# A change to a kernel

A Trainium2 kernel in Tile for eight cores. Each change is traced through the code before it is run; then its result is given, and at the end why.

## The inputs

From the reference program:

~~~python
kernel_name = 'mk_conv_preact_d2_conv_nchw256_cc35da'
~~~

The reference program's inputs, by name, type and shape, before any split over the cores:

~~~text
x: bfloat16 [8, 256, 64, 64]
L0_conv_w_qkv: bfloat16 [768, 256, 1, 1]
L0_conv_w_dw: bfloat16 [768, 1, 5, 5]
L0_conv_w_pw: bfloat16 [768, 8, 1, 1]
L0_conv_w_proj: bfloat16 [256, 512, 1, 1]
L1_conv_qkv_w: bfloat16 [768, 256]
L1_conv_out_w: bfloat16 [256, 256]
L1_conv_proj_lw: bfloat16 [64, 64]
L1_conv_proj_lb: bfloat16 [64]
~~~

## The kernel

This version passes the check below. Parts that the changes do not touch are left out, as marked.

~~~python
import concourse.bass as bass
import concourse.tile as tile
from concourse import mybir
from concourse.masks import make_identity
BF = mybir.dt.bfloat16
F32 = mybir.dt.float32
U32 = mybir.dt.uint32
AF = mybir.ActivationFunctionType
ALU = mybir.AluOpType
AX = mybir.AxisListType
PSUM = bass.MemoryType.PSUM
DRAM = bass.MemoryType.DRAM
class Evac:
    def __init__(self, nc, act_every=2):
        self.nc = nc
        self.load = [0.0, 0.0]
    def pick(self, cols):
        d = self.load[0] + cols / 0.96 + 130
        a = self.load[1] + cols / 1.2 + 200
        if d <= a:
            self.load[0] = d
            return 0
        self.load[1] = a
        return 1
    def add(self, eng, ns):
        self.load[eng] += ns
    def cols(self, ap):
        n = 1
        for s in ap.shape[1:]:
            n *= s
        return n
    def copy(self, out, in_):
        if self.pick(self.cols(in_)) == 0:
            self.nc.vector.tensor_copy(out, in_)
        else:
            self.nc.scalar.activation(out, in_, AF.Copy)
    def relu(self, out, in_):
        if self.pick(self.cols(in_)) == 0:
            self.nc.vector.tensor_scalar_max(out, in_, 0.0)
        else:
            self.nc.scalar.activation(out, in_, AF.Relu)
def bcast(ap, dims):
    return ap
def group_norm(nc, ev, pool, pspool, src, dst, gmat, tag):
    st = pool.tile([128, 2, 8, 6], F32, name=tag + "st")
    mv = pool.tile([128, 2, 2], F32, name=tag + "mv")
    for t in range(2):
        for k in range(8):
            nc.vector.bn_stats(st[:, t, k, :], src[:, t, k * 512:(k + 1) * 512])
        nc.vector.bn_aggr(mv[:, t, :], st[:, t, :, :].rearrange("p a b -> p (a b)"))
    return gn_finish(nc, pool, pspool, mv, gmat, tag)
def gn_finish(nc, pool, pspool, mv, gmat, tag):
    s = pool.tile([128, 2, 2], F32, name=tag + "s")
    nc.vector.tensor_copy(s[:, :, 0], mv[:, :, 0])
    nc.vector.tensor_tensor(s[:, :, 1], mv[:, :, 0], mv[:, :, 0], op=ALU.mult)
    nc.vector.tensor_tensor(s[:, :, 1], s[:, :, 1], mv[:, :, 1], op=ALU.add)
    gp = pspool.tile([128, 512], F32, name=tag + "gp", tag="mm")
    nc.tensor.matmul(gp[:, 0:4], gmat[:], s[:].rearrange("p a b -> p (a b)"), start=True, stop=True)
    g = pool.tile([128, 2, 2], F32, name=tag + "g")
    nc.vector.tensor_copy(g[:].rearrange("p a b -> p (a b)"), gp[:, 0:4])
    sc = pool.tile([128, 2], F32, name=tag + "sc")
    bi = pool.tile([128, 2], F32, name=tag + "bi")
    var = pool.tile([128, 2], F32, name=tag + "var")
    nc.vector.tensor_tensor(var[:], g[:, :, 0], g[:, :, 0], op=ALU.mult)
    nc.vector.tensor_tensor(var[:], g[:, :, 1], var[:], op=ALU.subtract)
    nc.vector.tensor_scalar(var[:], var[:], 1e-5, None, op0=ALU.add)
    nc.scalar.activation(var[:], var[:], AF.Ln)
    nc.scalar.activation(sc[:], var[:], AF.Exp, scale=-0.5)
    nc.vector.tensor_tensor(bi[:], g[:, :, 0], sc[:], op=ALU.mult)
    nc.vector.tensor_scalar(bi[:], bi[:], -1.0, None, op0=ALU.mult)
    return sc, bi
def load_wT(nc, ev, pool, pspool, ident, src_rows, nrow_tiles, ncol_tiles, dst, tag):
    for t in range(nrow_tiles):
        w = pool.tile([128, ncol_tiles * 128], BF, name=tag + "w", tag="wload", bufs=3)
        for po, n, ap in src_rows(t):
            nc.sync.dma_start(out=w[po:po + n, :], in_=ap)
        pt = pspool.tile([128, 4, 128], BF, name=tag + "pt", tag="mm")
        for c in range(ncol_tiles):
            nc.tensor.transpose(pt[:, c, :], w[:, c * 128:(c + 1) * 128], ident[:])
        ev.copy(dst[:, 0:ncol_tiles, t * 128:(t + 1) * 128], pt[:, 0:ncol_tiles, :])
PITCH = 16
ROWS = 68
PH = PITCH * ROWS
QP = 4 * PH
def stage_l0(tc, nc, ev, ins, cst, x, x1, gst):
    ident, identf, gmat = cst["ident"], cst["identf"], cst["gmat"]
    eps15 = cst["eps15"]
    mask8 = cst["mask8"]
    with (
        tc.tile_pool(name="l0w", bufs=1) as wp,
        tc.tile_pool(name="l0d", bufs=1, space=DRAM) as dp,
        tc.tile_pool(name="l0o", bufs=1) as op_,
    ):
        wqkvT = wp.tile([128, 2, 768], BF, name="wqkvT")
        wprojT = wp.tile([128, 4, 256], BF, name="wprojT")
        aggq = op_.tile([128, 8, 1024], BF, name="aggq")
        qr = op_.tile([128, 2, QP], BF, name="qr")
        a1 = op_.tile([128, 2, 256], BF, name="a1")
        irep8 = op_.tile([128, 128, 8], BF, name="irep8")
        nc.gpsimd.tensor_copy(irep8[:], ident[:].unsqueeze(2).to_broadcast([128, 128, 8]))
        with (
            tc.tile_pool(name="l0a", bufs=1) as ap_,
            tc.tile_pool(name="l0ps", bufs=6, space=PSUM) as ps,
            tc.tile_pool(name="l0kv", bufs=1, space=PSUM) as pkv,
        ):
            sc, bi = group_norm(nc, ev, ap_, ps, x, None, gmat, "g1")
            xn = ap_.tile([128, 2, 4096], BF, name="xn")
            for t in range(2):
                nc.vector.tensor_scalar(xn[:, t, :], x[:, t, :], sc[:, t:t + 1], bi[:, t:t + 1], op0=ALU.mult, op1=ALU.add)
            wq = ins["L0_conv_w_qkv"][:, :, 0, 0].rearrange("(h p j) c -> p h j c", p=3, j=8)
            def rows(t):
                p, hf = t // 2, t % 2
                return [(h * 8, 8, wq[p, hf * 16 + h, :, :]) for h in range(16)]
            wraw = ap_.tile([128, 6, 256], BF, name="wraw")
            nc.sync.dma_start(out=wraw[:], in_=ins["L0_conv_w_qkv"][:, :, 0, 0].rearrange("(t q) c -> q t c", q=128))
            for t in range(6):
                pt = ps.tile([128, 2, 128], BF, name="wpt", tag="mm")
# ... lines 118 to 120 left out
                while o < (t + 1) * 128:
                    h, r = divmod(o, 24)
                    part, j = divmod(r, 8)
                    if r == 0 and o + 24 <= (t + 1) * 128:
                        n = ((t + 1) * 128 - o) // 24
                        for pt_ in range(3):
# ... lines 127 to 135 left out
            wpraw = ap_.tile([128, 2, 512], BF, name="wpraw")
            nc.sync.dma_start(out=wpraw[:], in_=ins["L0_conv_w_proj"][:, :, 0, 0].rearrange("(t q) c -> q t c", q=128))
            for t in range(2):
                pt = ps.tile([128, 4, 128], BF, name="wppt", tag="mm")
# ... lines 140 to 142 left out
            dwt = ap_.tile([128, 6, 25], BF, name="dwt")
            pwt = ap_.tile([128, 6, 8], BF, name="pwt")
# ... lines 145 to 150 left out
            pwx = ap_.tile([128, 6, 2, 8], BF, name="pwx")
            for hh in range(2):
                nc.vector.tensor_scalar(pwx[:, :, hh, :], pwt[:], cst["parity"][:, hh:hh + 1], None, op0=ALU.mult)
            dwrep = ap_.tile([128, 48, 25], BF, name="dwrep")
            pwrep = ap_.tile([128, 48, 16], BF, name="pwrep")
            irep = ap_.tile([128, 8, 8, 16], BF, name="irep")
            nc.vector.tensor_copy(irep[:], ident[:].rearrange("p (s c) -> p s c", c=16).unsqueeze(2).to_broadcast([128, 8, 8, 16]))
            pwr = ap_.tile([128, 6, 8, 16], BF, name="pwr")
            nc.vector.tensor_copy(pwr[:], pwx[:].rearrange("p t a b -> p t (a b)").unsqueeze(2).to_broadcast([128, 6, 8, 16]))
            for t in range(6):
                pa = ps.tile([128, 512], F32, name="pa", tag="mm")
# ... lines 162 to 169 left out
            dall = ap_.tile([128, 240, 4], BF, name="dall")
            tmp = ap_.tile([128, 240, 4, 5], BF, name="dtmp", tag="win", bufs=2)
# ... lines 172 to 179 left out
            qstore = dp.tile([6, 128, QP], BF, name="qstore")
            kv1 = pkv.tile([128, 2, 129], F32, name="kv1")
            kv2 = pkv.tile([128, 2, 129], F32, name="kv2")
            order = [4, 2, 5, 3, 0, 1]
            kvbufs = [ap_.tile([128, 512 + 2], BF, name=f"k1_{i}") for i in range(4)]
# ... lines 185 to 187 left out
            akv = [ap_.tile([128, 8, 4, 257], BF, name=f"akv{i}", tag="akv", bufs=2) for i in range(2)]
            for b in akv:
                nc.gpsimd.memset(b[:, :, :, 256:257], 1.0)
            qpt = [ap_.tile([128, QP], BF, name=f"qp{i}") for i in range(2)]
            def zero_pads(q):
                v = q.rearrange("p (f h b) -> p f h b", f=4, b=PITCH)
                nc.gpsimd.memset(v[:, :, 0:2, :], 0.0)
                nc.gpsimd.memset(v[:, :, 66:68, :], 0.0)
            wins = {}
            cws = {}
            def proj_tile(idx):
                t = order[idx]
                q = qr[:, t, :] if t < 2 else qpt[idx % 2][:]
                if t < 2 or idx < 2:
                    zero_pads(q)
                v = q.rearrange("p (f h b) -> p f h b", f=4, b=PITCH)
                for ch in range(8):
                    pp = ps.tile([128, 512], F32, name="pp", tag="mm")
                    for c in range(2):
                        nc.tensor.matmul(pp[:], wqkvT[:, c, t * 128:(t + 1) * 128], xn[:, c, ch * 512:(ch + 1) * 512], start=(c == 0), stop=(c == 1))
                    ev.copy(v[:, :, 2 + ch * 8:10 + ch * 8, 0:16], pp[:].rearrange("p (h b f) -> p f h b", f=4, b=16))
                nc.sync.dma_start(out=qstore[t], in_=q)
                win = ap_.tile([128, 8, PH], BF, name="win", tag="win", bufs=2)
                for j in range(8):
                    ph = (j - 2) % 4
                    sh = (j - 2) // 4
                    src = qstore[t].rearrange("(s c) f -> c s f", c=16)
                    eng = nc.sync if j % 2 == 0 else nc.gpsimd
                    eng.dma_start(out=win[j * 16:(j + 1) * 16, :, :], in_=src[:, :, ph * PH + sh: ph * PH + PH + sh])
                wz = win[:].rearrange("p s (h b) -> p s h b", b=PITCH)
                nc.gpsimd.memset(wz[0:32, :, :, 0:1], 0.0)
                nc.gpsimd.memset(wz[96:128, :, :, 15:16], 0.0)
                wins[t] = win
                cw = ap_.tile([128, 8, 20, 16], BF, name="cw", tag="cw", bufs=2)
                nc.gpsimd.tensor_tensor(
                    cw[:],
                    dall_v[:, t * 8:(t + 1) * 8, :].unsqueeze(3).to_broadcast([128, 8, 20, 16]),
                    pwrep[:, t * 8:(t + 1) * 8, :].unsqueeze(2).to_broadcast([128, 8, 20, 16]), op=ALU.mult)
                cws[t] = cw
            def conv_kv(idx):
# ... lines 228 to 232 left out
                for m in range(8):
                    pc = ps.tile([128, 512], F32, name="pc", tag="mm")
# ... lines 235 to 245 left out
            def CONVW(win, s, r0):
                return win[:, s, r0 * 16:(r0 + 8) * 16]
            def kv2_acc(half):
                b = akv[half]
                for m in range(8):
                    for w in range(4):
                        nc.tensor.matmul(kv2[:, half, :], b[:, m, w, 0:128], b[:, m, w, 128:257],
                                         start=(m == 0 and w == 0 and half == 0), stop=(m == 7 and w == 3), skip_group_check=True)
            def conv_q(t):
                win, cw = wins[t], cws[t]
                wv = win[:].rearrange("p s (h b) -> p s h b", b=PITCH)
                for pr in range(4):
                    for nh in range(2):
                        pc = ps.tile([128, 512], F32, name="pq", tag="mm")
                        for dy in range(5):
                            for s2 in range(2):
                                s = pr * 2 + s2
                                r0 = nh * 32 + dy
                                nc.tensor.matmul(
                                    pc[s2 * 64:(s2 + 1) * 64, :],
                                    cw[:, s, dy * 4:(dy + 1) * 4, :].rearrange("p a b -> p (a b)"),
                                    wv[:, s, r0:r0 + 32, 0:16],
                                    start=(dy == 0), stop=(dy == 4))
                        ev.relu(aggq[:, t * 4 + pr, nh * 512:(nh + 1) * 512], pc[:])
            def kv1_tiles(lo, hi):
                for t in range(lo, hi):
                    pk = ps.tile([128, 512], F32, name="pk", tag="mm")
                    for c in range(2):
                        nc.tensor.matmul(pk[:], xn[:, c, t * 128:(t + 1) * 128], wqkvT[:, c, 256:768], start=(c == 0), stop=(c == 1))
                    b = kvbufs[t % 4]
                    ev.relu(b[:, 0:256], pk[:, 0:256])
                    ev.copy(b[:, 256:514].rearrange("p (a v) -> p a v", a=2)[:, :, 0:128], pk[:, 256:512].rearrange("p (a v) -> p a v", a=2))
                    for hf in range(2):
                        nc.tensor.matmul(kv1[:, hf, :], b[:, hf * 128:(hf + 1) * 128], b[:, 256 + hf * 129:256 + (hf + 1) * 129],
                                         start=(t == 0 and hf == 0), stop=(t == 31), skip_group_check=True)
            def fold(kv, hf, woff, tag):
                m1 = ap_.tile([128, 128], BF, name=tag + "m", tag="m1", bufs=2)
                nc.vector.tensor_tensor(m1[:], kv[:, hf, 0:128], mask8[:], op=ALU.mult)
                pt = ps.tile([128, 128], BF, name=tag + "t", tag="mm")
                nc.tensor.transpose(pt[:], m1[:], ident[:])
                m1T = ap_.tile([128, 128], BF, name=tag + "mT", tag="m1T", bufs=2)
                nc.vector.tensor_copy(m1T[:], pt[:])
                pa = ps.tile([128, 256], F32, name=tag + "a", tag="mm")
                nc.tensor.matmul(pa[:], m1T[:], wprojT[:, woff + hf, :], start=True, stop=True)
                return pa
            def branch1():
                ksc = ap_.tile([128, 2, 32], BF, name="ksc")
# ... lines 293 to 299 left out
                rc = ap_.tile([128, 2, 512], BF, name="rc1")
                for bk in range(2):
                    pd = ps.tile([128, 512], F32, name="pd1", tag="mm")
# ... lines 303 to 306 left out
                    ln = ap_.tile([128, 512], F32, name="ln1", tag="ln", bufs=1)
                    nc.scalar.activation(ln[:], pd[:], AF.Ln, bias=eps15[:])
                    nc.scalar.activation(rc[:, bk, :], ln[:], AF.Exp, scale=-1.0)
                for j in range(8):
                    for hf in range(2):
                        pr = ps.tile([128, 512], F32, name="pr1", tag="mm")
# ... lines 313 to 316 left out
            def branch2_w():
                a2 = ap_.tile([128, 2, 256], BF, name="a2")
                ks2 = ap_.tile([128, 2], BF, name="ks2")
                for hf in range(2):
                    ev.copy(a2[:, hf, :], fold(kv2, hf, 2, "f2")[:])
                    nc.vector.tensor_copy(ks2[:, hf:hf + 1], kv2[:, hf, 128:129])
                irep2 = ap_.tile([128, 4, 2, 4, 16], BF, name="irep2")
                for tt in range(4):
                    nc.gpsimd.tensor_copy(irep2[:, tt, :, :, :], ident[:, tt * 32:(tt + 1) * 32].rearrange("p (s o) -> p s o", s=2).unsqueeze(2).to_broadcast([128, 2, 4, 16]))
                a2r = ap_.tile([128, 8, 256], BF, name="a2r")
                pk = ps.tile([128, 8], F32, name="pk2", tag="mm")
                for t in range(0, 8, 2):
                    pa = ps.tile([128, 2, 256], F32, name="pa2", tag="mm")
                    for i in range(2):
                        l = irep2[:, (t + i) % 4, :, :, :].rearrange("p s w o -> p (s w o)")
                        nc.tensor.matmul(pa[:, i, :], l, a2[:, (t + i) // 4, :], start=True, stop=True)
                    ev.copy(a2r[:, t:t + 2, :], pa[:])
                for t in range(8):
                    l = irep2[:, t % 4, :, :, :].rearrange("p s w o -> p (s w o)")
                    nc.tensor.matmul(pk[:, t:t + 1], l, ks2[:, t // 4:t // 4 + 1], start=True, stop=True)
                kr = ap_.tile([128, 8], F32, name="kr")
                nc.vector.tensor_copy(kr[:], pk[:])
                for w in range(4):
                    nc.vector.tensor_scalar(a2z[:, w, :, :], a2r[:], cst["wmask"][:, w:w + 1], None, op0=ALU.mult)
                ksc2 = ap_.tile([128, 8, 32], BF, name="ksc2")
                nc.gpsimd.memset(ksc2[:], 0.0)
                for t in range(8):
                    nc.vector.tensor_scalar(ksc2[:, t, (t % 2) * 16:(t % 2 + 1) * 16], mask8[:, ::8], kr[:, t:t + 1], None, op0=ALU.mult)
                return ksc2
            def branch2_q(ksc2):
                rc = ap_.tile([128, 2, 512], BF, name="rc2")
                for nh in range(2):
                    pd = ps.tile([128, 512], F32, name="pd2", tag="mm")
                    for t in range(8):
                        c4 = t // 2
                        nc.tensor.matmul(pd[c4 * 32:(c4 + 1) * 32, :], ksc2[:, t, :], aggq[:, t, nh * 512:(nh + 1) * 512], start=(t % 2 == 0), stop=(t % 2 == 1), tile_position=(0, c4 * 32))
                    ln = ap_.tile([128, 512], F32, name="ln2", tag="ln", bufs=1)
                    nc.scalar.activation(ln[:], pd[:], AF.Ln, bias=eps15[:])
                    nc.scalar.activation(rc[:, nh, :], ln[:], AF.Exp, scale=-1.0)
                for nh in range(2):
                    for t in range(8):
                        pr = ps.tile([128, 512], F32, name="pr2", tag="mm")
                        nc.tensor.matmul(pr[:], irep8[:, t * 16:(t + 1) * 16, :].rearrange("p a b -> p (a b)"), rc[:, nh, :], start=True, stop=True)
                        q = aggq[:, t, nh * 512:(nh + 1) * 512]
                        nc.vector.tensor_tensor(q, q, pr[:], op=ALU.mult)
            def final():
                for nh in range(2):
                    for ph in range(4):
                        j = ph * 2 + nh
                        for mt in range(2):
                            pj = ps.tile([128, 512], F32, name="pj", tag="mm")
                            for k in range(2):
                                nc.tensor.matmul(pj[:], a1[:, k, mt * 128:(mt + 1) * 128], q1s[:, k, j * 512:(j + 1) * 512], start=(k == 0), stop=False)
                            for t in range(8):
                                nc.tensor.matmul(pj[:], a2z[:, ph, t, mt * 128:(mt + 1) * 128], aggq[:, t, nh * 512:(nh + 1) * 512], start=False, stop=(t == 7))
                            xv = x[:, mt, :].rearrange("p (h b f) -> p f h b", f=4, b=16)[:, ph, nh * 32:(nh + 1) * 32, :]
                            x1v = x1[:, mt, :].rearrange("p (h b f) -> p f h b", f=4, b=16)[:, ph, nh * 32:(nh + 1) * 32, :]
                            nc.vector.tensor_tensor(x1v, pj[:].rearrange("p (h b) -> p h b", b=16), xv, op=ALU.add)
                            nc.vector.bn_stats(gst["st"][:, mt, j, :], x1v)
                            nc.vector.tensor_reduce(gst["xbp"][:, mt, ph, nh * 32:(nh + 1) * 32], x1v, axis=AX.X, op=ALU.add)
            proj_tile(0)
# ... lines 378 to 389 left out
            a2z = ap_.tile([128, 4, 8, 256], BF, name="a2z", tag="akv", bufs=2)
            q1s = ap_.tile([128, 2, 4096], BF, name="q1s", tag="akv", bufs=2)
# ... lines 392 to 396 left out
            branch2_q(ksc2)
            final()
def make_consts(tc, nc, pool):
    c = {}
    ident = pool.tile([128, 128], BF, name="ident")
    make_identity(nc, ident[:])
    identf = pool.tile([128, 128], F32, name="identf")
    make_identity(nc, identf[:])
    c["ident"], c["identf"] = ident, identf
    eps15 = pool.tile([128, 1], F32, name="eps15")
    nc.vector.memset(eps15[:], 1e-15)
    c["eps15"] = eps15
    m8 = pool.tile([128, 128], F32, name="mask8")
    nc.gpsimd.memset(m8[:], 1.0)
    v = m8[:].rearrange("p (a e) -> p a e", e=8)
    nc.gpsimd.affine_select(v, v, pattern=[[-8, 16], [0, 8]], compare_op=ALU.is_ge, fill=0.0, base=0, channel_multiplier=1)
    nc.gpsimd.affine_select(v, v, pattern=[[8, 16], [0, 8]], compare_op=ALU.is_ge, fill=0.0, base=7, channel_multiplier=-1)
    c["mask8"] = m8
    g = pool.tile([128, 128], F32, name="gmat")
    nc.vector.tensor_scalar(g[:], m8[:], 0.125, None, op0=ALU.mult)
    c["gmat"] = g
    par = pool.tile([128, 2], F32, name="parity")
    with nc.allow_low_precision("0/1 sums"):
        nc.vector.tensor_reduce(par[:], m8[:].rearrange("p (a q e) -> p q a e", q=2, e=8)[:, :, :, 0:1].rearrange("p q a e -> p q (a e)"), axis=AX.X, op=ALU.add)
    c["parity"] = par
    tp = pool.tile([128, 4, 5], BF, name="toep")
    nc.gpsimd.memset(tp[:], 1.0)
    nc.gpsimd.affine_select(tp[:], tp[:], pattern=[[-16, 4], [-16, 5]], compare_op=ALU.is_ge, fill=0.0, base=0, channel_multiplier=1)
    nc.gpsimd.affine_select(tp[:], tp[:], pattern=[[16, 4], [16, 5]], compare_op=ALU.is_ge, fill=0.0, base=15, channel_multiplier=-1)
    c["toep"] = tp
    wm = pool.tile([128, 4], F32, name="wmask")
    nc.vector.tensor_reduce(wm[:], m8[:].rearrange("p (s w h e) -> p w s h e", s=2, w=4, e=8)[:, :, :, :, 0], axis=AX.XY, op=ALU.add)
    c["wmask"] = wm
    return c
# ... lines 431 to 434 left out
def stage_l1(tc, nc, ev, ins, cst, x1, emit_out, gst):
    ident, identf, gmat, iota64 = cst["ident"], cst["identf"], cst["gmat"], cst["iota64"]
    with tc.tile_pool(name="l1o", bufs=1) as op_:
        ksg = op_.tile([128, 64, 2, 64], BF, name="ksg")
        vsg = op_.tile([128, 2, 64, 64], BF, name="vsg")
        qc = op_.tile([128, 2, 4096], BF, name="qc")
        cq = op_.tile([128, 2, 4096], BF, name="cq")
        kq = op_.tile([128, 2, 64, 65], BF, name="kq")
        ohb = op_.tile([128, 2, 2, 64, 6], BF, name="ohb")
        nc.gpsimd.memset(ohb[:], 0.0)
        comp = op_.tile([128, 2, 64], BF, name="comp")
        wo2T = op_.tile([128, 2, 256], BF, name="wo2T")
        w2lT = op_.tile([128, 4, 256], BF, name="w2lT")
        bout = op_.tile([128, 2], F32, name="bout")
        ones = op_.tile([128, 64], BF, name="ones")
        nmT = op_.tile([128, 8, 128], BF, name="nmT")
        flag = op_.tile([1, 1], I32, name="flag")
        nc.gpsimd.memset(nmT[:], 0.0)
        nc.gpsimd.memset(ones[:], 1.0)
        def mm_chain():
            last = [False]
            def mm(*args, **kw):
                m = nc.tensor.matmul(*args, start=True, stop=True, **kw)
                if last[0]:
                    tc.keep_in_program_order(m)
                last[0] = True
            return mm
        def gather_k(g, kg, i, pg):
            mm = mm_chain()
            for kk in range(2):
                for h2 in range(2):
                    mm(pg[h2 * 64:(h2 + 1) * 64, kk * 192:(kk + 1) * 192].rearrange("p (a x) -> p a x", a=2), ksg[:, i * 2 + kk, h2, :],
                       ohb[:, h2, :, g * 16:(g + 1) * 16, :].rearrange("p a n t -> p a (n t)"))
            ev.copy(kg[:].rearrange("p a n t k -> p k (a n t)")[:, i * 2:i * 2 + 2, :], pg[:, 0:384].rearrange("p (k x) -> p k x", k=2))
        def gather_v(g, vg, i, pg):
            mm = mm_chain()
            h2, e0 = i % 2, (i // 2) * 4
            for ee in range(4):
                for tp in range(2):
                    mm(pg[tp * 64:(tp + 1) * 64, ee * 96:(ee + 1) * 96].rearrange("p (a n t) -> p a n t", a=2, n=16), vsg[:, h2, e0 + ee, :],
                       ohb[:, h2, :, g * 16:(g + 1) * 16, tp::2])
            ev.copy(vg[h2][:].rearrange("p a n t e -> p e (a n t)")[:, e0:e0 + 4, :], pg[:, 0:384].rearrange("p (e x) -> p e x", e=4))
        def scores_T(g, hp, n2, kg, p1):
            for h2 in range(2):
                for np_ in range(2):
                    n = g * 16 + np_ * 8 + n2
                    nc.tensor.matmul(p1[h2][np_ * 64:(np_ + 1) * 64, 0:384], qc[h2 * 64:(h2 + 1) * 64, hp, n * 64:(n + 1) * 64],
                                     kg[h2 * 64:(h2 + 1) * 64, hp, np_ * 8 + n2, :, :].rearrange("p t k -> p (t k)"), start=True, stop=True)
        kg = op_.tile([128, 2, 16, 6, 64], BF, name="kg")
        with (
            tc.tile_pool(name="l1a", bufs=1) as ap_,
            tc.tile_pool(name="l1d", bufs=1, space=DRAM) as dp,
            tc.tile_pool(name="l1ps", bufs=7, space=PSUM) as ps,
        ):
            mv2 = ap_.tile([128, 2, 2], F32, name="mv2")
            for t in range(2):
                nc.vector.bn_aggr(mv2[:, t, :], gst["st"][:, t, :, :].rearrange("p a b -> p (a b)"))
            sc, bi = gn_finish(nc, ap_, ps, mv2, gmat, "g2")
            xn = ap_.tile([128, 2, 4096], BF, name="xn2")
            for ch in range(8):
                for t in range(2):
                    o = slice(ch * 512, (ch + 1) * 512)
                    nc.vector.tensor_scalar(xn[:, t, o], x1[:, t, o], sc[:, t:t + 1], bi[:, t:t + 1], op0=ALU.mult, op1=ALU.add)
            kvbT = ap_.tile([128, 128, 65], BF, name="kvbT")
            xb = ap_.tile([128, 2, 64], F32, name="xb")
            nc.vector.tensor_reduce(xb[:], gst["xbp"][:].rearrange("p t f n -> p t n f"), axis=AX.X, op=ALU.add)
            nc.vector.tensor_scalar(xb[:], xb[:], 1.0 / 64.0, None, op0=ALU.mult)
            for t in range(2):
                nc.vector.tensor_scalar(xb[:, t, :], xb[:, t, :], sc[:, t:t + 1], bi[:, t:t + 1], op0=ALU.mult, op1=ALU.add)
            woT = ap_.tile([128, 4, 256], BF, name="woT")
            w2T = ap_.tile([128, 2, 768], BF, name="w2T")
            wraw = ap_.tile([128, 6, 256], BF, name="wraw2", tag="wtmp")
            nc.sync.dma_start(out=wraw[:], in_=ins["L1_conv_qkv_w"][:, :].rearrange("(t q) c -> q t c", q=128))
            for t in range(6):
                pt = ps.tile([128, 2, 128], BF, name="wpt2", tag="mm")
# ... lines 510 to 512 left out
            w2f = ap_.tile([128, 2, 512], F32, name="w2f", tag="wtmp")
            nc.gpsimd.tensor_copy(w2f[:], w2T[:, :, 0:512])
            wor = ap_.tile([128, 2, 4, 64], BF, name="wor")
            nc.sync.dma_start(out=wor[:], in_=ins["L1_conv_out_w"][:, :].rearrange("(t q) (h e) -> q t h e", q=128, e=64))
            wod = ap_.tile([128, 2, 4, 2, 64], BF, name="wod")
            for u in range(2):
                nc.gpsimd.tensor_copy(wod[:, :, :, u, :], wor[:])
            for t in range(2):
                pt = ps.tile([128, 4, 128], BF, name="wopt", tag="mm")
# ... lines 522 to 524 left out
                pt2 = ps.tile([128, 2, 128], BF, name="wopt2", tag="mm")
# ... lines 526 to 528 left out
            pl = ap_.tile([64, 2, 64], BF, name="pl")
            for u in range(2):
                nc.sync.dma_start(out=pl[:, u, :], in_=ins["L1_conv_proj_lw"][:, :])
            lb = ap_.tile([64, 1], BF, name="lb")
            nc.sync.dma_start(out=lb[:], in_=ins["L1_conv_proj_lb"][:].unsqueeze(1))
            for h2 in range(2):
                pw = ps.tile([128, 512], F32, name="pw2", tag="mm")
                nc.tensor.matmul(pw[:], pl[:].rearrange("p a b -> p (a b)"), woT[0:64, h2 * 2:h2 * 2 + 2, :].rearrange("p a b -> p (a b)"), start=True, stop=True)
                nc.scalar.copy(w2lT[:, h2 * 2:h2 * 2 + 2, :], pw[:].rearrange("p (a b) -> p a b", a=2))
            pb = ps.tile([128, 512], F32, name="pb2", tag="mm")
# ... lines 539 to 542 left out
            def topk():
                pq = ps.tile([128, 4, 64], F32, name="pqb", tag="mm")
# ... lines 545 to 548 left out
                qkb = ap_.tile([128, 4, 64], F32, name="qkb")
                nc.vector.tensor_copy(qkb[:], pq[:])
                yield
                scr = ap_.tile([64, 2, 2, 64], F32, name="scr")
                for h2 in range(2):
                    pss = ps.tile([128, 512], F32, name="pss", tag="mm")
# ... lines 555 to 558 left out
                mx8 = ap_.tile([64, 4, 8], F32, name="mx8")
                ix8 = ap_.tile([64, 4, 8], U32, name="ix8")
# ... lines 561 to 565 left out
                ixf = ap_.tile([64, 4, 8], F32, name="ixf")
                nc.vector.tensor_copy(ixf[:], ix8[:])
                oh = ap_.tile([64, 2, 6, 2, 64], BF, name="oh")
# ... lines 569 to 572 left out
                pt = ps.tile([128, 2, 6, 64], BF, name="poh", tag="mm")
# ... lines 574 to 581 left out
                cs = ap_.tile([128, 2, 64], F32, name="cs")
# ... lines 583 to 586 left out
            kvd = dp.tile([128, 2, 64, 65], BF, name="kvd")
            selq = ap_.tile([128, 16, 32], BF, name="selq")
# ... lines 589 to 592 left out
            red = ap_.tile([128, 2], F32, name="red")
            nc.gpsimd.memset(red[:], 0.0)
            kacc = ap_.tile([128, 32], F32, name="kacc")
            def tok_gen(mq):
                cks, v1s = {}, {}
                for st in range(16 + 2):
                    tp = st
                    if tp < 16:
                        def proj(name, o):
                            p = ps.tile([128, 8, 64], F32, name=name, tag="mm")
                            for i in range(2):
                                for c in range(2):
                                    t = tp * 2 + i
                                    nc.tensor.matmul(p[:, i * 4:(i + 1) * 4, :].rearrange("p a b -> p (a b)"), xn[:, c, t * 128:(t + 1) * 128], w2T[:, c, o:o + 256], start=(c == 0), stop=(c == 1))
                            return p
                        p1 = proj("p1", 256)
                        ck = ap_.tile([128, 8, 64], BF, name="ck", tag="ck", bufs=4)
                        if mq is None:
                            nc.scalar.activation(ck[:], p1[:], AF.Exp)
                        else:
                            mx = ap_.tile([128, 2, 8], F32, name="mx", tag="mx", bufs=2)
                            nc.vector.tensor_reduce(mx[:, 0, :], p1[:], axis=AX.X, op=ALU.max)
                            ks = ap_.tile([128, 8, 64], F32, name="ks", tag="wtmp")
# ... lines 616 to 622 left out
                        z = ap_.tile([128, 2, 8], F32, name="z", tag="z", bufs=3)
                        nc.vector.tensor_reduce(z[:, 0, :], ck[:], axis=AX.X, op=ALU.add)
                        nc.vector.reciprocal(z[:, 1, :], z[:, 0, :])
                        v1 = ap_.tile([128, 8, 65], BF, name="v1", tag="v1", bufs=4)
# ... lines 627 to 631 left out
                    if tp >= 0:
                        pkb = [ps.tile([128, 512], F32, name=f"pkb{b}", tag="mm") for b in range(2)]
# ... lines 634 to 641 left out
                        if tp % 4 == 0:
                            kvb = ap_.tile([128, 2, 16, 65], BF, name="kvb", tag="kvb", bufs=2)
# ... lines 644 to 654 left out
            def kvs_gen():
                for kp in range(32):
                    k0 = kp * 2
                    pk = ps.tile([128, 2, 2, 128], F32, name="pks", tag="mm")
# ... lines 659 to 663 left out
                    junk = ap_.tile([128, 256], BF, name="junk", tag="junk", bufs=2)
# ... lines 665 to 668 left out
            psq = ps.tile([128, 512], F32, name="psq", tag="psq", bufs=1)
            def q_proj(ch, hp):
                pq_ = ps.tile([128, 512], F32, name="pqc", tag="mm")
                for c in range(2):
                    nc.tensor.matmul(pq_[:], w2T[:, c, hp * 128:(hp + 1) * 128], xn[:, c, ch * 512:(ch + 1) * 512], start=(c == 0), stop=(c == 1), skip_group_check=True)
                return pq_
            def q_gen():
                for ch in range(8):
                    for hp in range(2):
                        pq_ = q_proj(ch, hp)
                        ev.copy(qc[:, hp, ch * 512:(ch + 1) * 512], pq_[:])
                        nc.scalar.activation(cq[:, hp, ch * 512:(ch + 1) * 512], pq_[:], AF.Exp)
                        ev.add(1, 520)
                        sq = ap_.tile([128, 512], BF, name="sq", tag="sq", bufs=2)
                        nc.gpsimd.tensor_tensor(sq[:], qc[:, hp, ch * 512:(ch + 1) * 512], qc[:, hp, ch * 512:(ch + 1) * 512], op=ALU.mult)
                        j = ch * 2 + hp
                        nc.tensor.matmul(psq[0:32, :], selq[:, j, :], sq[:], start=(j == 0), stop=(j == 15), skip_group_check=True)
                        yield
# ... lines 687 to 699 left out
            prd = ps.tile([128, 2, 128], F32, name="prd", tag="mm")
            for a in range(2):
                nc.tensor.matmul(prd[0:1, a, :], red[:, a:a + 1], identf[:], start=True, stop=True)
            rmx = ap_.tile([1, 2], F32, name="rmx")
            nc.vector.tensor_reduce(rmx[:], prd[0:1, :, :], axis=AX.X, op=ALU.max)
            unsafe = ap_.tile([1, 1], F32, name="unsafe")
            nc.vector.tensor_tensor(unsafe[:], rmx[:, 0:1], rmx[:, 1:2], op=ALU.mult)
            lim = ap_.tile([1, 2], F32, name="lim")
# ... lines 708 to 714 left out
            def comp_gen():
                for e0 in range(0, 65, 8):
                    ne = min(8, 65 - e0)
                    pcs = [ps.tile([128, 8, 64], F32, name=f"pcs{b}", tag="mm") for b in range(2)]
# ... lines 719 to 729 left out
            for i in range(32):
                gather_k(0, kg, i, ps.tile([128, 512], F32, name="pgk0", tag="mm"))
# ... lines 732 to 735 left out
            with tc.If(rv != 0):
                mq = ap_.tile([128, 128], BF, name="mq")
                mqT = ap_.tile([128, 128], BF, name="mqT")
                for _ in tok_gen(mq):
                    pass
                ptm = ps.tile([128, 128], BF, name="ptm", tag="mm")
# ... lines 742 to 754 left out
                for g in (3, 2, 1, 0):
                    for i in range(32):
                        gather_k(g, kg, i, ps.tile([128, 512], F32, name="pgf", tag="mm"))
                    for hp in range(2):
                        mxs = ap_.tile([128, 2, 64], F32, name="mxs", tag="mxs", bufs=1)
                        nc.gpsimd.memset(mxs[:], 0.0)
                        for n2 in range(8):
                            p1 = [ps.tile([128, 512], F32, name=f"p1m{h2}", tag="mm") for h2 in range(2)]
# ... lines 763 to 765 left out
                        mxb = ap_.tile([128, 128], BF, name="mxb", tag="mxb", bufs=1)
                        nc.vector.tensor_scalar(mxb[:], mxs[:].rearrange("p a b -> p (a b)"), -1.0, None, op0=ALU.mult)
                        pm = ps.tile([128, 128], BF, name="pm", tag="mm")
                        nc.tensor.transpose(pm[:], mxb[:], ident[:])
                        nc.vector.tensor_copy(nmT[:, g * 2 + hp, :], pm[:])
        with (
            tc.tile_pool(name="l1m", bufs=1) as mp,
            tc.tile_pool(name="l1mps", bufs=8, space=PSUM) as ps,
        ):
            def T1(name):
                return ps.tile([128, 512], F32, name=name, tag="t")
            kgt, vgt, ptt, osb, olb, rbt, yt = {}, {}, {}, {}, {}, {}, {}
            def gk(g, i):
                if i == 0:
                    kgt[g] = kg
                gather_k(g, kgt[g], i, T1("pgk"))
            def gv(g, i):
                if i == 0:
                    vgt[g] = [mp.tile([128, 2, 16, 3, 64], BF, name=f"vg{h}", tag="vg", bufs=2) for h in range(2)]
                gather_v(g, vgt[g], i, T1("pgv"))
            def score(g, hp, n2):
                if n2 == 0:
                    ptt[g, hp] = [mp.tile([128, 6, 8, 64], BF, name=f"pT{h2}", tag="pT", bufs=4) for h2 in range(2)]
# ... lines 789 to 805 left out
            def recip(key, den):
                rb = mp.tile([128, 512], F32, name="rb", tag="rb", bufs=2)
                nc.scalar.activation(rb[:], den[:], AF.Ln)
                nc.scalar.activation(rb[:], rb[:], AF.Exp, scale=-1.0)
                ev.add(1, 980)
                rbt[key] = rb
            def lin_den(g, hp):
                if hp == 0:
                    olb[g] = mp.tile([128, 4, 512], BF, name="olb", tag="olb", bufs=1)
                ck = mp.tile([128, 16, 64], BF, name="cqk", tag="cqk", bufs=2)
# ... lines 816 to 826 left out
            def lin_num(g, hp):
                lab = [T1(f"lab{h2}") for h2 in range(2)]
                for n2 in range(8):
                    for h2 in range(2):
                        rr = slice(h2 * 64, (h2 + 1) * 64)
                        for np_ in range(2):
                            n = g * 16 + np_ * 8 + n2
                            r = slice(np_ * 64, (np_ + 1) * 64)
                            nc.tensor.matmul(lab[h2][r, n2 * 64:(n2 + 1) * 64], kq[rr, hp, n, 0:64], cq[rr, hp, n * 64:(n + 1) * 64], start=True, stop=True)
                for h2 in range(2):
                    nc.vector.tensor_tensor(olb[g][:, hp * 2 + h2, :], lab[h2][:], rbt["l", g, hp, h2][:], op=ALU.mult)
                    ev.add(0, 600)
            def av_den(g, hp, np_):
                oab = T1("oad")
                for t3 in range(3):
                    for h2 in range(2):
                        nc.tensor.matmul(oab[h2 * 64:(h2 + 1) * 64, :], ones[:], ptt[g, hp][h2][:, np_ * 3 + t3, :, :].rearrange("p n q -> p (n q)"), start=(t3 == 0), stop=(t3 == 2))
                recip(("s", g, hp, np_), oab)
            def av_num(g, hp, np_):
                if (hp, np_) == (0, 0):
                    osb[g] = mp.tile([128, 2, 2, 512], BF, name="osb", tag="osb", bufs=1)
                oab = T1("oab")
                for n2 in range(8):
                    for t3 in range(3):
                        for h2 in range(2):
                            nc.tensor.matmul(oab[h2 * 64:(h2 + 1) * 64, n2 * 64:(n2 + 1) * 64], vgt[g][h2][:, hp, np_ * 8 + n2, t3, :],
                                             ptt[g, hp][h2][:, np_ * 3 + t3, n2, :], start=(t3 == 0), stop=(t3 == 2))
                nc.vector.tensor_tensor(osb[g][:, hp, np_, :], oab[:], rbt["s", g, hp, np_][:], op=ALU.mult)
                ev.add(0, 600)
            def outp(g, mt, nps=(0, 1)):
                n0 = g * 16
                f = {a: T1(f"f{a}") for a in nps}
# ... lines 859 to 872 left out
            for g in range(4):
# ... lines 874 to 884 left out
                for i in range(32):
                    if g < 3:
                        gk(g + 1, i)
                    if i in side:
                        side[i]()
                    if g == 3 and i == 9:
                        for mt in range(2):
                            outp(3, mt, (0,))
            for mt in range(2):
                outp(3, mt, (1,))
def more_consts(tc, nc, pool, c):
    io = pool.tile([128, 64], F32, name="iota64")
    nc.gpsimd.iota(io[:], pattern=[[1, 64]], base=0, channel_multiplier=0, allow_small_or_imprecise_dtypes=True)
    c["iota64"] = io
def input_shard_spec():
    return {"x": (("core_a", "core_b", "hbm"), None, None, None)}
def kernel(tc, ins, outs):
    nc = tc.nc
    out = outs[0]
    with tc.tile_pool(name="c", bufs=1) as cp, tc.tile_pool(name="od", bufs=1, space=DRAM) as dp:
        cst = make_consts(tc, nc, cp)
        more_consts(tc, nc, cp, cst)
        nc.scalar.preload_act_table_set("natural_log_exp_and_others")
        ev = Evac(nc)
        gst = {"st": cp.tile([128, 2, 8, 6], F32, name="g2st"), "xbp": cp.tile([128, 2, 4, 64], F32, name="xbp")}
        x1 = cp.tile([128, 2, 4096], BF, name="x1")
        for t in range(2):
            nc.sync.dma_start(out=x1[:, t, :], in_=ins["x"][0, t * 128:(t + 1) * 128, :, :].rearrange("c h w -> c (h w)"))
        stage_l0(tc, nc, ev, ins, cst, x1, x1, gst)
        def emit_out(g, nps, y, mp, kg):
            last = g == 3
            for k in range(1 if last else 2):
                if last:
                    pieces = [(mt, nps[0]) for mt in range(2)]
                    if nps[0] == 0:
                        ea = kg[:].rearrange("p a n t k -> p (a n t k)")[:, 0:8192].rearrange("p (a r f) -> p a r f", a=2, r=8)
                        dst = [ea[:, 0, :, :], ea[:, 1, :, :]]
                    else:
                        dst = [mp.tile([128, 8, 512], BF, name=f"eb{i}", tag="vg", bufs=2)[:] for i in range(2)]
                else:
                    pieces = [(k, 0), (k, 1)]
                    dst = [mp.tile([128, 8, 512], BF, name="es", tag="es", bufs=1)[:], dp.tile([8, 128, 512], BF, name="ed", tag="ed", bufs=4)[:]]
                with tc.collective(replica_groups=[list(range(8))], shared_outs=dst, sems=2) as cc:
                    for c, (mt, a) in enumerate(pieces):
                        o = g * 1024 + a * 512
                        sb = last or c == 0
                        cc.remote_dma_broadcast_einops(dst[c], y[:, mt, o:o + 512], remote_sem=cc.sems[c], repeat="R p f -> S p R f" if sb else "R p f -> S R p f")
                    for c in range(2):
                        cc.wait_inc(cc.sems[c], 16, acquire=[dst[c]])
                for c, (mt, a) in enumerate(pieces):
                    o = g * 1024 + a * 512
                    sb = last or c == 0
# ... lines 937 to 940 left out
~~~

## The check

Each version is built for the chip and then run in the instruction-level simulator with its race detector on. The run must end, and the outputs must be finite and agree with the reference within bounds. A version can fail by a data race, a semaphore race, a deadlock, NaN or inf, wrong values, a read of memory that it has not written, or a refusal by the build. The simulator fills memory that was never written with NaN and refuses most reads of bytes that still belong to an earlier tile. Tile gives a tile its slot at its first write; tiles of one tag take their slots in the order in which the code first writes them, while other ready work may be reordered; a deadlock over slots is found when the kernel is built. The race detector takes semaphore waits and drains, with what follows from them, as order. Queue order serves between TensorE's matmuls and transposes, except in the row-tile case below; on another engine it does not order a compute instruction's write after an earlier compute instruction's read, whatever the distance. It also counts as data races, when nothing orders them, two engines on one PSUM bank and 32-partition quadrant, reads included; two matmuls from different row tiles of one tiling mode into one bank and quadrant; and two Pool instructions in which different Q7 cores both read or both write the same 16 partitions, the cores being counted from each operand's start partition. A wait on an engine's compute instruction covers its earlier compute instructions. Most reads of SBUF or PSUM bytes last written under another tensor's name are refused, padding included.

## Change 1, to the kernel above

~~~diff
--- before.py
+++ after.py
@@ -1,3 +1,4 @@
+from contextlib import ExitStack
 import concourse.bass as bass
 import concourse.tile as tile
 from concourse import mybir
@@ -49,11 +50,13 @@
             nc.vector.bn_stats(st[:, t, k, :], src[:, t, k * 512:(k + 1) * 512])
         nc.vector.bn_aggr(mv[:, t, :], st[:, t, :, :].rearrange("p a b -> p (a b)"))
     return gn_finish(nc, pool, pspool, mv, gmat, tag)
-def gn_finish(nc, pool, pspool, mv, gmat, tag):
-    s = pool.tile([128, 2, 2], F32, name=tag + "s")
-    nc.vector.tensor_copy(s[:, :, 0], mv[:, :, 0])
-    nc.vector.tensor_tensor(s[:, :, 1], mv[:, :, 0], mv[:, :, 0], op=ALU.mult)
-    nc.vector.tensor_tensor(s[:, :, 1], s[:, :, 1], mv[:, :, 1], op=ALU.add)
+def gn_finish(nc, pool, pspool, mv, gmat, tag, moments=None):
+    s = moments
+    if s is None:
+        s = pool.tile([128, 2, 2], F32, name=tag + "s")
+        nc.vector.tensor_copy(s[:, :, 0], mv[:, :, 0])
+        nc.vector.tensor_tensor(s[:, :, 1], mv[:, :, 0], mv[:, :, 0], op=ALU.mult)
+        nc.vector.tensor_tensor(s[:, :, 1], s[:, :, 1], mv[:, :, 1], op=ALU.add)
     gp = pspool.tile([128, 512], F32, name=tag + "gp", tag="mm")
     nc.tensor.matmul(gp[:, 0:4], gmat[:], s[:].rearrange("p a b -> p (a b)"), start=True, stop=True)
     g = pool.tile([128, 2, 2], F32, name=tag + "g")
@@ -100,9 +103,10 @@
         nc.gpsimd.tensor_copy(irep8[:], ident[:].unsqueeze(2).to_broadcast([128, 128, 8]))
         with (
             tc.tile_pool(name="l0a", bufs=1) as ap_,
-            tc.tile_pool(name="l0ps", bufs=6, space=PSUM) as ps,
-            tc.tile_pool(name="l0kv", bufs=1, space=PSUM) as pkv,
+            ExitStack() as banks,
         ):
+            ps = banks.enter_context(tc.tile_pool(name="l0ps", bufs=6, space=PSUM))
+            pkv = banks.enter_context(tc.tile_pool(name="l0kv", bufs=1, space=PSUM))
             sc, bi = group_norm(nc, ev, ap_, ps, x, None, gmat, "g1")
             xn = ap_.tile([128, 2, 4096], BF, name="xn")
             for t in range(2):
@@ -361,19 +365,31 @@
                         nc.vector.tensor_tensor(q, q, pr[:], op=ALU.mult)
             def final():
                 for nh in range(2):
-                    for ph in range(4):
-                        j = ph * 2 + nh
-                        for mt in range(2):
-                            pj = ps.tile([128, 512], F32, name="pj", tag="mm")
-                            for k in range(2):
-                                nc.tensor.matmul(pj[:], a1[:, k, mt * 128:(mt + 1) * 128], q1s[:, k, j * 512:(j + 1) * 512], start=(k == 0), stop=False)
-                            for t in range(8):
-                                nc.tensor.matmul(pj[:], a2z[:, ph, t, mt * 128:(mt + 1) * 128], aggq[:, t, nh * 512:(nh + 1) * 512], start=False, stop=(t == 7))
-                            xv = x[:, mt, :].rearrange("p (h b f) -> p f h b", f=4, b=16)[:, ph, nh * 32:(nh + 1) * 32, :]
-                            x1v = x1[:, mt, :].rearrange("p (h b f) -> p f h b", f=4, b=16)[:, ph, nh * 32:(nh + 1) * 32, :]
-                            nc.vector.tensor_tensor(x1v, pj[:].rearrange("p (h b) -> p h b", b=16), xv, op=ALU.add)
-                            nc.vector.bn_stats(gst["st"][:, mt, j, :], x1v)
-                            nc.vector.tensor_reduce(gst["xbp"][:, mt, ph, nh * 32:(nh + 1) * 32], x1v, axis=AX.X, op=ALU.add)
+                    for wi in range(2):
+                        pj = [[ps.tile([128, 512], F32, name=f"pj{mt}", tag="mm") for mt in range(2)] for _ in range(2)]
+                        for wp in range(2):
+                            j = (wp * 2 + wi) * 2 + nh
+                            for mt in range(2):
+                                for k in range(2):
+                                    nc.tensor.matmul(pj[wp][mt][:], a1[:, k, mt * 128:(mt + 1) * 128], q1s[:, k, j * 512:(j + 1) * 512], start=(k == 0), stop=False)
+                        for t in range(8):
+                            for step in range(2):
+                                for s2 in range(2):
+                                    for wp in range(2):
+                                        mt = s2 ^ step
+                                        r = slice(s2 * 64 + wp * 32, s2 * 64 + wp * 32 + 32)
+                                        nc.tensor.matmul(pj[wp][mt][:], a2z[r, wp * 2 + wi, t, mt * 128:(mt + 1) * 128], aggq[r, t, nh * 512:(nh + 1) * 512],
+                                                         start=False, stop=(t == 7 and step == 1), tile_position=(r.start, 0))
+                        for wp in range(2):
+                            ph = wp * 2 + wi
+                            j = ph * 2 + nh
+                            for mt in range(2):
+                                xv = x[:, mt, :].rearrange("p (h b f) -> p f h b", f=4, b=16)[:, ph, nh * 32:(nh + 1) * 32, :]
+                                x1v = x1[:, mt, :].rearrange("p (h b f) -> p f h b", f=4, b=16)[:, ph, nh * 32:(nh + 1) * 32, :]
+                                nc.vector.tensor_tensor(x1v, pj[wp][mt][:].rearrange("p (h b) -> p h b", b=16), xv, op=ALU.add)
+                                junk = ap_.tile([128, 32, 16], BF, name="junk", tag="junk", bufs=2)
+                                nc.scalar.activation(junk[:], x1v, AF.Square, accum_out=gst["sq"][:, mt, j:j + 1])
+                                nc.vector.tensor_reduce(gst["xbp"][:, mt, ph, nh * 32:(nh + 1) * 32], x1v, axis=AX.X, op=ALU.add)
             proj_tile(0)
             proj_tile(1)
             kv1_tiles(0, 16)
@@ -394,6 +410,8 @@
             ksc2 = branch2_w()
             conv_q(0)
             conv_q(1)
+            banks.close()
+            ps = banks.enter_context(tc.tile_pool(name="l0ps2", bufs=8, space=PSUM))
             branch2_q(ksc2)
             final()
 def make_consts(tc, nc, pool):
@@ -486,18 +504,19 @@
             tc.tile_pool(name="l1d", bufs=1, space=DRAM) as dp,
             tc.tile_pool(name="l1ps", bufs=7, space=PSUM) as ps,
         ):
-            mv2 = ap_.tile([128, 2, 2], F32, name="mv2")
-            for t in range(2):
-                nc.vector.bn_aggr(mv2[:, t, :], gst["st"][:, t, :, :].rearrange("p a b -> p (a b)"))
-            sc, bi = gn_finish(nc, ap_, ps, mv2, gmat, "g2")
+            xb = ap_.tile([128, 2, 64], F32, name="xb")
+            nc.vector.tensor_reduce(xb[:], gst["xbp"][:].rearrange("p t f n -> p t n f"), axis=AX.X, op=ALU.add)
+            mom = ap_.tile([128, 2, 2], F32, name="mom")
+            nc.vector.tensor_reduce(mom[:, :, 0], xb[:], axis=AX.X, op=ALU.add)
+            nc.vector.tensor_reduce(mom[:, :, 1], gst["sq"][:], axis=AX.X, op=ALU.add)
+            nc.vector.tensor_scalar(mom[:], mom[:], 1.0 / 4096.0, None, op0=ALU.mult)
+            sc, bi = gn_finish(nc, ap_, ps, None, gmat, "g2", moments=mom)
             xn = ap_.tile([128, 2, 4096], BF, name="xn2")
             for ch in range(8):
                 for t in range(2):
                     o = slice(ch * 512, (ch + 1) * 512)
                     nc.vector.tensor_scalar(xn[:, t, o], x1[:, t, o], sc[:, t:t + 1], bi[:, t:t + 1], op0=ALU.mult, op1=ALU.add)
             kvbT = ap_.tile([128, 128, 65], BF, name="kvbT")
-            xb = ap_.tile([128, 2, 64], F32, name="xb")
-            nc.vector.tensor_reduce(xb[:], gst["xbp"][:].rearrange("p t f n -> p t n f"), axis=AX.X, op=ALU.add)
             nc.vector.tensor_scalar(xb[:], xb[:], 1.0 / 64.0, None, op0=ALU.mult)
             for t in range(2):
                 nc.vector.tensor_scalar(xb[:, t, :], xb[:, t, :], sc[:, t:t + 1], bi[:, t:t + 1], op0=ALU.mult, op1=ALU.add)
@@ -906,7 +925,7 @@
         more_consts(tc, nc, cp, cst)
         nc.scalar.preload_act_table_set("natural_log_exp_and_others")
         ev = Evac(nc)
-        gst = {"st": cp.tile([128, 2, 8, 6], F32, name="g2st"), "xbp": cp.tile([128, 2, 4, 64], F32, name="xbp")}
+        gst = {"sq": cp.tile([128, 2, 8], F32, name="g2sq"), "xbp": cp.tile([128, 2, 4, 64], F32, name="xbp")}
         x1 = cp.tile([128, 2, 4096], BF, name="x1")
         for t in range(2):
             nc.sync.dma_start(out=x1[:, t, :], in_=ins["x"][0, t * 128:(t + 1) * 128, :, :].rearrange("c h w -> c (h w)"))
~~~

### Trace

1. The diff in order.
- Import of `ExitStack`.
- `gn_finish` takes `moments`, which replaces `s`.
- PSUM pools `l0ps` (6 banks) and `l0kv` are opened through `banks`.
- `final()` holds four `pj` banks at once. The a2z matmuls shrink to 32-row slices with `tile_position=(r.start, 0)`. `bn_stats` becomes a ScalarE Square with `accum_out` into `gst["sq"]`, plus a `junk` tile.
- `banks.close()`, then `l0ps2` with 8 banks, before `branch2_q`.
- `stage_l1` forms `mom` from `xbp` and `sq`; `xb` moves up.
- `gst["st"]` becomes `gst["sq"]`, [128, 2, 8] F32.

2. `gn_finish`: with `moments=mom`, `s[:]` is [128,2,2] F32, so the matmul rhs `s[:].rearrange("p a b -> p (a b)")` has 4 columns as before. The first call passes none and builds `s` itself. Closed.

3. Banks. `kv1` and `kv2` are 2*129*4 = 1032 bytes each, one bank each, so 6 + 2 = 8. After `banks.close()` all 8 are free for `l0ps2`. Does `branch2_q` still see the closed pool? `ps` is a local of `stage_l0` captured by closures; the assignment `ps = banks.enter_context(...)` rebinds that same variable, so `branch2_q` and `final` allocate from `l0ps2`. Does anything still read `kv2`? Its printed readers, `fold(kv2, ...)` and `kv2[:, hf, 128:129]`, are in `branch2_w`, called before the close; `conv_q` also comes before it. The new tiles' first accesses are matmuls that write them. Closed.

4. Slots of `pj`. Each `wi` trip makes four tiles of tag `mm`: pj[0][0], pj[0][1], pj[1][0], pj[1][1]. First writes come from the a1 loop, wp 0 then 1, mt 0 then 1, the same order. With 8 slots, two trips fit; the third trip (nh=1, wi=0) waits for the first trip's tensor_tensor readers, which depend only on earlier matmuls. No cycle.

5. Values. Do 32 rows suffice for phase ph? `irep2` copies into [tt, s, w, o], flattened "(s w o)" with 2*4*16, so a row is s*64 + w*16 + o. Rows of phase w lie in block s*64 + (w//2)*32. With ph = wp*2 + wi, ph//2 = wp, giving `slice(s2*64 + wp*32, ... + 32)`. For ph=3: wp=1, rows 32..63 and 96..127, while true rows are 48..63 and 112..127. The other half is zeroed by `wmask`. Both s2 blocks are visited for each mt: at step 0 mt = s2, at step 1 mt = 1 - s2. The sum is complete.

6. Flags. `start=(k == 0)` on the full-array matmul clears the bank; later ones have `start=False` and add. At t=7, step=1 each of the four tiles gets exactly one matmul, with `stop=True`. Each output is [128, 512] fp32, 2048 bytes, one bank. Operands start at partitions 0, 32, 64 and 96, matching `tile_position`, which the Trainium skill's tensor-engine page allows. No refusal follows.

7. Ordering of the a2z matmuls. For one t, by hand:
- step 0: s2=0: wp=0 → pj[0][0], row tile 0; wp=1 → pj[1][0], row tile 32. s2=1: wp=0 → pj[0][1], row tile 64; wp=1 → pj[1][1], row tile 96.
- step 1: s2=0: wp=0 → pj[0][1], row tile 0; wp=1 → pj[1][1], row tile 32. s2=1: wp=0 → pj[0][0], row tile 64; wp=1 → pj[1][0], row tile 96.

Within a step the four row tiles hit four different banks. Across steps, is anything ordering row tile 64 into pj[0][1] (step 0) before row tile 0 into pj[0][1] (step 1)? One instruction, on row tile 96, stands between them.

8. Search for an ordering edge. Both are TensorE instructions. The code has no `keep_in_program_order` here, no other engine between them, and no semaphore or drain. Tile gives two TensorE instructions on one bank queue order only. The Trainium skill's PSUM page says that different row tiles may not access one bank at the same time, that software must synchronise them, and that such writes in one bank and quadrant raise a collision or give silently wrong sums. The check likewise excepts row tiles from queue order.

9. Could matmul program order close it? The tensor-engine page says matmuls start and complete in order, but also that row-tiled ones overlap, with starts about 4 ns apart. Completion order therefore does not separate the two writes: at N=512 each streams for roughly 213 ns warm. Row tile 0 at step 1 must follow row tile 0 at step 0 on the same rows, yet row tile 64 of step 0 starts a few ns after that one and can still be draining. The swizzle spaces the conflicts but supplies no wait. The pair repeats at t=0 with wp=0 and wp=1, again between step 1 of t and step 0 of t+1 (pj[0][0]: row tile 64, then row tile 0), through t=7, in all four (nh, wi) trips. By contrast, `scores_T` and `lin_num`, which use 64-row tiles, give each h2 its own bank through `p1[h2]` and `lab[h2]`.

10. The a1 matmuls before them use all 128 rows, so they are not another row tile of the same 32-row mode. The pair in step 9 does not need them.

11. Evacuation. `tensor_tensor` reads `pj` in PSUM and `xv` in SBUF: one PSUM input, legal. `x` and `x1` are the same tile, element for element. Square reads `x1v` in SBUF and writes `junk`, 32*16*2 = 1024 bytes, two slots: small. `sq[:, mt, j]` with j = ph*2 + nh covers 0..7 for both mt, so every column is written before `stage_l1` reduces it. The accumulator output is one fp32 word per partition.

12. `stage_l1`. `xb` sums `xbp` over four phases; the sum over 64 divided by 4096 is the mean. `sq` over 4096 is the second moment. `mom` is fully written before the scale. `xb` is later scaled by 1/64 in place, after `mom` has read it; Tile orders that. The removed `st` has no printed reader left. Closed.

13. Weighing. Pools, flags, row mapping and moments all hold. The accumulation from row tiles 0 and 64 (and 32 and 96) into one shared bank has only queue order, which does not count across row tiles, and it occurs on every schedule. The expected first failure is a data race on a PSUM bank in `final()`.

Verdict before the run: it fails with a data race (chance of passing: 9 in 100).

### Result

The version failed with a data race.

~~~text
concourse.bass_interp.WorkerRaceCondition: Worker process crashed during simulation: 1 (exit code 1), 2 (exit code 1), 3 (exit code 1), 4 (exit code 1), 5 (exit code 1), 6 (exit code 1), 7 (exit code 1), 8 (exit code 1)
Worker 1 raised bass_rust.PsumBankConflict: PSUM bank conflict (core 0): PE WRITE(pj1_2779) and the earlier PE WRITE(pj1_2779) both use PSUM bank 1, partitions 0-31, and nothing orders them: the earlier instruction is PE instruction #3877 and engine PE is only synchronized with PE instructions through #3857. PSUM collision: two Tensor Engine matmuls from different row tiles (stationary operands at SBUF partitions 64 and 0, tiling mode 32x128) write the same PSUM bank quadrant (partitions 0-127 and 0-127) without ordering. The PE array runs different row tiles of one tiling mode concurrently; o [cut]
Prior Instruction I-2792 :  PE Matmult out=[dt.float32@pj1_2779_set:[[512, 128], [1, 512]]] in=[dt.bfloat16@aggq_143_set+524288:[[8192, 32], [1, 512]], dt.bfloat16@a2z_2292_set+524416:[[8192, 32], [1, 128]]] start_tensor_calc=False stop_tensor_calc=False tile_size=(32, 128) tile_position=(64, 0) ldweights=False  layer=timed_kernel
Current Instruction I-2794 :  PE Matmult out=[dt.float32@pj1_2779_set:[[512, 128], [1, 512]]] in=[dt.bfloat16@aggq_143_set:[[8192, 32], [1, 512]], dt.bfloat16@a2z_2292_set+128:[[8192, 32], [1, 128]]] start_tensor_calc=False stop_tensor_calc=False tile_size=(32, 128) tile_position=(0, 0) ldweights=False  layer=timed_kernel
Prior Instruction Traceback:
File "kernel.py", line 932, in kernel
stage_l0(tc, nc, ev, ins, cst, x1, x1, gst)
File "kernel.py", line 416, in stage_l0
final()
File "kernel.py", line 381, in final
nc.tensor.matmul(pj[wp][mt][:], a2z[r, wp * 2 + wi, t, mt * 128:(mt + 1) * 128], aggq[r, t, nh * 512:(nh + 1) 
~~~

## Trying a fix

Steps 7 and 8 found it: I-2792, row tile 64, and I-2794, row tile 0, both write pj1_2779 in bank 1 with nothing ordering them. Each row tile needs its own bank, with the two partial sums added after the matmuls. The message is cut.

~~~diff
--- before.py
+++ after.py
@@ -367,25 +367,24 @@
                 for nh in range(2):
                     for wi in range(2):
-                        pj = [[ps.tile([128, 512], F32, name=f"pj{mt}", tag="mm") for mt in range(2)] for _ in range(2)]
-                        for wp in range(2):
-                            j = (wp * 2 + wi) * 2 + nh
-                            for mt in range(2):
+                        for mt in range(2):
+                            pj = [[ps.tile([128, 512], F32, name=f"pj{s2}", tag="mm") for s2 in range(2)] for _ in range(2)]
+                            for wp in range(2):
+                                j = (wp * 2 + wi) * 2 + nh
                                 for k in range(2):
-                                    nc.tensor.matmul(pj[wp][mt][:], a1[:, k, mt * 128:(mt + 1) * 128], q1s[:, k, j * 512:(j + 1) * 512], start=(k == 0), stop=False)
-                        for t in range(8):
-                            for step in range(2):
+                                    nc.tensor.matmul(pj[wp][0][:], a1[:, k, mt * 128:(mt + 1) * 128], q1s[:, k, j * 512:(j + 1) * 512], start=(k == 0), stop=False)
+                            for t in range(8):
                                 for s2 in range(2):
                                     for wp in range(2):
-                                        mt = s2 ^ step
                                         r = slice(s2 * 64 + wp * 32, s2 * 64 + wp * 32 + 32)
-                                        nc.tensor.matmul(pj[wp][mt][:], a2z[r, wp * 2 + wi, t, mt * 128:(mt + 1) * 128], aggq[r, t, nh * 512:(nh + 1) * 512],
-                                                         start=False, stop=(t == 7 and step == 1), tile_position=(r.start, 0))
-                        for wp in range(2):
-                            ph = wp * 2 + wi
-                            j = ph * 2 + nh
-                            for mt in range(2):
+                                        nc.tensor.matmul(pj[wp][s2][:], a2z[r, wp * 2 + wi, t, mt * 128:(mt + 1) * 128], aggq[r, t, nh * 512:(nh + 1) * 512],
+                                                         start=(t == 0 and s2 == 1), stop=(t == 7), tile_position=(r.start, 0))
+                            for wp in range(2):
+                                ph = wp * 2 + wi
+                                j = ph * 2 + nh
                                 xv = x[:, mt, :].rearrange("p (h b f) -> p f h b", f=4, b=16)[:, ph, nh * 32:(nh + 1) * 32, :]
                                 x1v = x1[:, mt, :].rearrange("p (h b f) -> p f h b", f=4, b=16)[:, ph, nh * 32:(nh + 1) * 32, :]
-                                nc.vector.tensor_tensor(x1v, pj[wp][mt][:].rearrange("p (h b) -> p h b", b=16), xv, op=ALU.add)
+                                sm = ap_.tile([128, 32, 16], F32, name="sm", tag="ln", bufs=1)
+                                nc.vector.tensor_tensor(sm[:], pj[wp][1][:].rearrange("p (h b) -> p h b", b=16), xv, op=ALU.add)
+                                nc.vector.tensor_tensor(x1v, pj[wp][0][:].rearrange("p (h b) -> p h b", b=16), sm[:], op=ALU.add)
                                 junk = ap_.tile([128, 32, 16], BF, name="junk", tag="junk", bufs=2)
                                 nc.scalar.activation(junk[:], x1v, AF.Square, accum_out=gst["sq"][:, mt, j:j + 1])
~~~

Each pj bank now receives one 32-row tile, after the full-array a1 matmuls in two of the four. Four banks per trip leave two trips in the 8 slots. The fp32 partial sum sm takes 2048 bytes, the size of the ln slot it shares, so SBUF use stays equal, and each addition reads one PSUM input. The remaining risk is a fault the race hid: the Square accumulator, the moments in stage_l1, or left-out readers. That weighs little. Chance of passing: 85 in 100.

The patched version passed the check.

The run confirms that one row tile per bank removes the conflict and that the outputs, which rest on the new moments, agree within bounds; the patched version was not run on a chip. The patch cures the fault and keeps the 32-row slices on four row tiles. It gives up holding both `mt` halves in one trip, and adds a VectorE addition per piece through `sm`, whose single `ln` slot makes successive pieces take turns. No printed line shows another place to mend.

## Why change 1 failed

The deciding rule is in the check and in the Trainium skill's PSUM page: different row tiles of one tiling mode may not write one bank and quadrant unordered, and queue order does not serve across row tiles. Before the change each a2z matmul used all 128 rows, so `final()` had no row tiles to conflict. A chip can be harmed too: the PSUM page measured error 1004 for such writes at four or more fp32 columns, and here there are 512. This kernel on a chip: not run.

The trace in hindsight. The forecast was right. Step 7 decided it by hand, step 8 found no wait, and step 9 showed that program order of matmuls does not close it; the offsets 524416 and 128 in `a2z` are partitions 64 and 0 at t=0, mt=1. The failing run stopped there, so it did not test steps 5, 11 and 12. The patched version keeps the 32-row slices, the `sq` sums, the second pool and an evacuation with one PSUM input per `tensor_tensor`, and its pass supports steps 2, 3, 5, 11 and 12. Its evacuation uses two additions, where step 11 has a single one. The trace named no second fault, and the patched version's pass shows none behind the first.

To carry over. When a matmul is split into row tiles that write a shared PSUM bank, list the row tile, bank and quadrants of each write, also where other matmuls stand between; two writes from different row tiles of one tiling mode into one bank and quadrant need a wait through another engine or other synchronisation, since swizzled issue order is none. Giving each row tile its own bank and adding the partial sums afterwards removes the need.
